# A change to a kernel

A Trainium2 kernel in raw Bass. Each change is traced through the code before it is run; then its result is given, and at the end why.

## The inputs

From the reference program:

~~~python
kernel_name = 'mk_conv_seq_d2_conv_nchw256_r4_1c3e29'
~~~

The reference program's inputs, by name, type and shape:

~~~text
x: float32 [32, 64, 16, 16]
L0_conv_gamma: float32 [64]
L0_conv_beta: float32 [64]
L1_conv_tm1_w: float32 [4, 64, 3, 3]
L1_conv_tm1_b: float32 [4]
L1_conv_tr1_w: float32 [2, 64, 3, 3]
L1_conv_tr1_b: float32 [2]
L1_conv_dcn1_w: float32 [64, 64, 3, 3]
L1_conv_bn1_g: float32 [64]
L1_conv_bn1_b: float32 [64]
L1_conv_tm2_w: float32 [4, 64, 3, 3]
L1_conv_tm2_b: float32 [4]
L1_conv_tr2_w: float32 [2, 64, 3, 3]
L1_conv_tr2_b: float32 [2]
L1_conv_dcn2_w: float32 [64, 64, 3, 3]
L1_conv_bn2_g: float32 [64]
L1_conv_bn2_b: float32 [64]
~~~

## The kernel

This version passes the check below. Parts that the changes do not touch are left out, as marked.

~~~python
from contextlib import ExitStack
from itertools import accumulate
import concourse.bass as bass
from concourse import mybir
F32 = mybir.dt.float32
F16 = mybir.dt.float16
U32 = mybir.dt.uint32
ALU = mybir.AluOpType
ACT = mybir.ActivationFunctionType
P = 128
B, C, H, W = 32, 64, 16, 16
HW = H * W
PAIRS = B // 2
TAPS = 9
HALVES = HW // P
ROWS_PER_CHUNK = P // W
PH, PW = H + 2, W + 2
OFFS = 6
TILE_COLS = 32
TAP_ROWS = 2 * OFFS
ROW_STEP = 10
TAP_ROW = [4 + k for k in range(TAPS)]
CENTRE = TAPS // 2
WC_COLS = (TAPS - 1) * TAP_ROWS + TILE_COLS
SP_TAPS = (4, 1, 7, 3)
POOL_TAPS = (0, 2, 5, 6, 8)
EPS = 1e-5
X_CHUNKS = 4
CHUNK_PAIRS = PAIRS // X_CHUNKS
GROUP = 2
JOIN_PAIRS = (1, 2, 2, 2, 2, 2, 2, 2, 1)
JOINS = [slice(sum(JOIN_PAIRS[:j]), sum(JOIN_PAIRS[:j + 1])) for j in range(len(JOIN_PAIRS))]
BLOCK_TAPS = 3
BLOCKS = TAPS // BLOCK_TAPS
ACT_TAPS = 2
ROW_CODES, COL_CODES, COARSE, REST = slice(0, 8), slice(8, 24), slice(24, 28), slice(28, 32)
FEATS = 32
BLOCK_ROWS = BLOCK_TAPS * FEATS
BLOCK_COLS = BLOCK_TAPS * C
SLOTS = 4
SLICES = HW // C
SLICE_BLOCKS = BLOCKS * SLICES
SPOTS = SLICE_BLOCKS * BLOCK_TAPS
PLACES = 4 * SPOTS
SLICE_PLACES = PLACES // SLICES
PLACE_SCALE = 32.0
ROUND_TO_EVEN_PLACE = PLACE_SCALE * 1.5 * 2.0 ** 24
ROUND_TO_QUARTER = 1.5 * 2.0 ** 21
WEIGHT_UNIT = 2.0 / PLACE_SCALE ** 2
FEAT_OPS = 15
FEAT_OP_NEEDS = {2: 1, 3: 2, 4: 2, 5: 2, 6: 3, 7: 6, 8: 5, 9: 7, 10: 5, 11: 9, 12: 8, 13: 8, 14: 11, 15: 14}
FIRST_OPS, NEXT_OPS = range(1, 8), range(8, FEAT_OPS + 1)
PIXEL_ROWS = (slice(0, 3), slice(P - 3, P))
BN_OPS = 7
CONST_SIZES = dict(ident=P, fold=P, combine=2 * SLICE_PLACES, combine_taps=SLICE_PLACES, combine_pixels=SLICE_PLACES, iota=C, edges=2)
CONST_ENDS = list(accumulate(CONST_SIZES.values()))
CONSTS = {name: (end - size, end) for (name, size), end in zip(CONST_SIZES.items(), CONST_ENDS)}
CONST_COLS = CONST_ENDS[-1]
CODES = 16
CONST16_COLS = 3 * P + CODES
def wait(eng, sem, value):
    if isinstance(value, int) and value <= 0:
        return
    eng.wait_ge(sem, value)
def for_pairs(eng, first, body):
    body(first, 0, 0)
    body(first + 1, 1, 1)
    with eng.Fori(1, PAIRS // 2 - 2) as i:
        body(2 * i + first, 0, None)
        body(2 * i + first + 1, 1, None)
    for t in range(PAIRS - 4, PAIRS):
        body(first + t, t % 2, t)
def program(nc, x, consts, consts16, conv_w, conv_b, dcn_w, vecs, out):
    x_dram = x.rearrange("(t i) c h w -> (i c) t (h w)", i=2)
    out_dram = out.rearrange("(t i) c h w -> (i c) t (h w)", i=2)
    with ExitStack() as ctx:
        def sb(name, shape, dt=F32):
            return ctx.enter_context(nc.sbuf_tensor(name, shape, dt))
        def ps(name, shape, dt=F32):
            return ctx.enter_context(nc.psum_tensor(name, shape, dt))
        def sem(name):
            return ctx.enter_context(nc.semaphore(name))
        xs = sb("xs", [P, PAIRS, HW])
        raw = sb("raw", [P, PAIRS, HW])
        cst = sb("cst", [P, CONST_COLS])
# ... lines 86 to 106 left out
        S = sb("S", [P, 2, HALVES, BLOCK_TAPS, 2 * HW])
        Z = sb("Z", [P, 2, 2, HALVES, BLOCK_COLS])
        lower_sums = sb("lower_sums", [P, HW])
        sums = sb("sums", [P, 2, PAIRS])
        rinv = sb("rinv", [P, PAIRS])
        squares = sb("squares", [P, PAIRS, 2])
        gram_sb = sb("gram_sb", [P, C])
        neg_cos = sb("neg_cos", [P, C])
        top8 = sb("top8", [P, 8])
        top8_at = sb("top8_at", [P, 8], U32)
        partner = sb("partner", [P, 1])
        pick = sb("pick", [P, P])
        pick_t = sb("pick_t", [P, P])
        gmean = sb("gmean", [P, 2, PAIRS])
        gvar = sb("gvar", [P, PAIRS])
# ... lines 122 to 125 left out
        bmv = sb("bmv", [P, 2])
# ... lines 127 to 134 left out
        build_ps = ps("build_ps", [P, BLOCK_TAPS, 512])
        z_ps = ps("z_ps", [P, 2, 512])
        acc_ps = ps("acc_ps", [P, 2, 512])
        side_ps = ps("side_ps", [P, 2, HW])
        ident = cst[:, CONSTS["ident"][0]:CONSTS["ident"][1]]
        fold = cst[:, CONSTS["fold"][0]:CONSTS["fold"][1]]
        combine = cst[:, CONSTS["combine"][0]:CONSTS["combine"][1]]
        combine_taps = cst[:, CONSTS["combine_taps"][0]:CONSTS["combine_taps"][1]]
        combine_pixels = cst[:, CONSTS["combine_pixels"][0]:CONSTS["combine_pixels"][1]]
        edges = cst[:, CONSTS["edges"][0]:CONSTS["edges"][1]]
# ... lines 145 to 147 left out
        iota = cst[:, CONSTS["iota"][0]:CONSTS["iota"][1]]
        taken = feats[:, :, 0:BLOCK_TAPS, :]
        place_ps = side_ps[:, 1, 0:PLACES].rearrange("p (n s k) -> p n s k", s=SLICES, k=4 * BLOCK_TAPS)
        halves = (slice(0, C), slice(C, P))
        xn = raw
        xn_t = S[:, 0, 0, :, :]
        x_in = [sem(f"x_in{i}") for i in range(X_CHUNKS)]
        ident_in = sem("ident_in")
        consts_in = sem("consts_in")
# ... lines 157 to 159 left out
        cleared = sem("cleared")
        stat_step = sem("stat_step")
        sums_ready = sem("sums_ready")
        rinv_step = sem("rinv_step")
        norms = sem("norms")
        setup_dve = sem("setup_dve")
        xn_by_act = sem("xn_by_act")
        xn_by_dve = sem("xn_by_dve")
        xn_turned = sem("xn_turned")
        xn_t_ready = sem("xn_t_ready")
        gram_step = sem("gram_step")
        gstd_ready = sem("gstd_ready")
        norm0_ready = sem("norm0_ready")
# ... lines 173 to 207 left out
        bn_folded = sem("bn_folded")
# ... lines 209 to 215 left out
        def by_taps(T, layer):
            return T - 1 - 2 * layer
        def turned(T):
            return 16 * (T + 1)
        turned_ps = (acc_ps[:, 0, 0:2 * P], acc_ps[:, 1, 0:2 * P])
        def move_taps(eng, taps, shifted):
            for k in taps:
                by = (k // 3 - 1) * W + k % 3 - 1
                rows = slice(TAP_ROW[k], TAP_ROW[k] + (TAP_ROWS - 1) * ROW_STEP + 1, ROW_STEP)
                eng.dma_start(moved[rows, max(0, -by):HW - max(0, by)],
                              conv_sb[rows, max(0, by):HW + min(0, by)]).then_inc(shifted, 16)
        @block.sync
        def _(sp):
            for g in range(X_CHUNKS):
                chunk = slice(g * CHUNK_PAIRS, (g + 1) * CHUNK_PAIRS)
                sp.dma_start(xs[:, chunk, :], x_dram[:, chunk, :]).then_inc(x_in[g], 16)
                if g == 0:
                    sp.dma_start(ident, consts[:, 0:CONSTS["fold"][0]]).then_inc(ident_in, 16)
            sp.wait_ge(x_in[X_CHUNKS - 2], 16)
            sp.dma_start(cst[:, CONSTS["fold"][0]:CONST_COLS], consts[:, CONSTS["fold"][0]:CONST_COLS]).then_inc(consts_in, 16)
            sp.dma_start(cst16[:, :], consts16).then_inc(consts16_in, 16)
            def shift(T, layer, after_places=False):
                sp.wait_ge(masked, by_taps(T, layer))
                sp.sem_inc(turn_gate, 1)
                if after_places:
                    sp.wait_ge(places_done, T)
                move_taps(sp, SP_TAPS, shifted_by_sp)
            def turn_feats(T, parity, first_slice=0):
                sp.wait_ge(feat_step, FEAT_OPS * (T + 1))
                sp.sem_inc(turn_gate, 1)
                wait(sp, built, BLOCKS * (T - 1))
                sp.sem_inc(turn_gate, 1)
                sp.dma_start_transpose(feat_rows[:, parity, first_slice:, :],
                                       feats[:, first_slice:, :, :].rearrange("p n j f -> p (n j f)")).then_inc(feats_turned, 16)
            sp.wait_ge(cleared, 8)
            for rows in PIXEL_ROWS:
                sp.dma_start(moved[rows, :], consts[rows, CONST_COLS:CONST_COLS + HW]).then_inc(pixels_in, 16)
            for layer in range(2):
                first = PAIRS * layer
                turn_feats(first, 0, SLICES)
                shift(first + 2, layer)
                turn_feats(first + 1, 1)
                def body(T, parity, index):
                    if index is None or index < PAIRS - 3:
                        shift(T + 3, layer, index == 0)
                    if index is None or index < PAIRS - 2:
                        turn_feats(T + 2, parity)
                for t in range(PAIRS):
                    body(first + t, t % 2, t)
            for j, pairs in enumerate(JOINS):
                sp.wait_ge(rectified, j + 1)
                sp.dma_start(out_dram[:, pairs, :], raw[:, pairs, :]).then_inc(stored, 16)
            sp.wait_ge(stored, 16 * len(JOINS))
        @block.gpsimd
        def _(pool):
            pool.memset(bc[:, :], 0.0).then_inc(cleared, 1)
            pool.memset(bc_centre[:, :], 0.0).then_inc(cleared, 1)
            pool.memset(pick[:, :], 0.0).then_inc(cleared, 1)
            pool.memset(xpad[0][:, :, :], 0.0).then_inc(cleared, 1)
            pool.memset(xpad[1][:, :, :], 0.0).then_inc(cleared, 1)
            pool.memset(minus2[:, :], -2.0).then_inc(cleared, 1)
            pool.memset(moved[:, :], 0.0).then_inc(cleared, 1)
            pool.memset(feats[:, :, :, :].rearrange("p n j f -> p (n j f)"), 0.0).then_inc(cleared, 1)
            pool.wait_ge(cleared, 2)
            pool.dma_start(wc[:, :, :], conv_w).then_inc(weights_in, 16)
            for i in range(2):
                rows = slice(i * C, (i + 1) * C)
                pool.dma_start(vec[rows, :], vecs).then_inc(weights_in, 16)
                at = TAP_ROW[CENTRE] + i * OFFS * ROW_STEP
                pool.dma_start(bc_centre[at:at + (OFFS - 1) * ROW_STEP + 1:ROW_STEP, :], conv_b).then_inc(weights_in, 16)
                pool.dma_start(bc[i * OFFS:(i + 1) * OFFS, :], conv_b).then_inc(weights_in, 16)
            pool.wait_ge(x_in[X_CHUNKS - 2], 16)
            for i in range(2):
                rows = slice(i * C, (i + 1) * C)
                pool.dma_start(wz[rows, :, 0, :], dcn_w).then_inc(weights_in, 16)
            pool.wait_ge(consts_in, 16)
            pool.wait_ge(weights_in, 16 * 9)
            by_block = wz[:, :, :, :].rearrange("p l h (b t) -> p l h b t", b=BLOCKS)
            act_cols, dve_cols = slice(0, ACT_TAPS * C), slice(ACT_TAPS * C, BLOCK_COLS)
            for layer in range(2):
                pool.tensor_copy(by_block[:, layer, 1, :, act_cols], by_block[:, layer, 0, :, act_cols]).then_inc(wz_ready, 1)
                pool.tensor_scalar(by_block[:, layer, 1, :, dve_cols], by_block[:, layer, 0, :, dve_cols], -1.0, None,
                                   ALU.mult).then_inc(wz_ready, 1)
            def shift(T, layer, after_places=False):
                pool.wait_ge(conv_copied, T + 1)
                pool.sem_inc(mask_gate, 1)
                columns = conv_sb[:, :].rearrange("p (h w) -> p h w", w=W)[:, :, 0:W:W - 1]
                pool.tensor_tensor(columns, columns, edges.unsqueeze(1).broadcast_to([P, H, 2]), ALU.mult).then_inc(masked, 1)
                pool.wait_ge(masked, by_taps(T, layer))
                pool.sem_inc(mask_gate, 1)
                if after_places:
                    pool.wait_ge(places_done, T)
                move_taps(pool, POOL_TAPS, shifted_by_pool)
            def flatten(T, parity):
                wait(pool, padded, T + 1)
                pool.wait_ge(padded_by_dve, T // PAIRS + 1)
                wait(pool, z_done, BLOCKS * (T - 1))
                pool.sem_inc(pool_gate, 1)
                pool.tensor_copy(xflat[parity][:, :].rearrange("p (h w) -> p h w", w=W),
                                 xpad[parity][:, 1:H + 1, 1:W + 1]).then_inc(flattened, 1)
            for layer in range(2):
                first = PAIRS * layer
                if layer == 1:
                    pool.wait_ge(padded, PAIRS)
                    for t in range(PAIRS):
                        pool.tensor_scalar(xs[:, t, :], xs[:, t, :], scale0[:, t:t + 1], shift0[:, t:t + 1],
                                           ALU.mult, ALU.add).then_inc(residual, 1)
                flatten(first, 0)
                flatten(first + 1, 1)
                shift(first + 2, layer)
                def body(T, parity, index):
                    if index == 0:
                        flatten(T + 2, parity)
                    if index < PAIRS - 3:
                        shift(T + 3, layer, index == 0)
                    if 0 < index < PAIRS - 2:
                        flatten(T + 2, parity)
                for t in range(PAIRS):
                    body(first + t, t % 2, t)
        @block.scalar
        def _(act):
            def copy_turned(j):
                act.wait_ge(xn_turned, j + 1)
                if j >= 2:
                    act.wait_ge(gram_step, j - 1)
                act.activation(xn_t[:, j % 2, :], build_ps[:, j % 2, :], ACT.Copy).then_inc(xn_t_ready, 1)
            def norm(g):
                chunk = slice(g * CHUNK_PAIRS, (g + 1) * CHUNK_PAIRS)
                act.wait_ge(stat_step, 4 * (g + 1))
                act.activation(rinv[:, chunk], sums[:, 1, chunk], ACT.Sqrt).then_inc(norms, 1)
            norm(0)
            for g in range(X_CHUNKS - 1):
                act.wait_ge(rinv_step, 2 * (g + 1))
                for t in (g * CHUNK_PAIRS + 2, g * CHUNK_PAIRS + 3):
                    act.activation(xn[:, t, :], xs[:, t, :], ACT.Copy, scale=rinv[:, t:t + 1]).then_inc(xn_by_act, 1)
                norm(g + 1)
                copy_turned(2 * g)
                copy_turned(2 * g + 1)
            copy_turned(PAIRS // 2 - 2)
            copy_turned(PAIRS // 2 - 1)
            act.wait_ge(setup_dve, 12)
            act.activation(gstd[:, :], gvar[:, :], ACT.Sqrt).then_inc(gstd_ready, 1)
            def pad(T, parity, t, layer, lines=H):
                wait(act, conv_done, T - 1)
                wait(act, flattened, T - 1)
                inner = xpad[parity][:, 1:lines + 1, 1:W + 1]
                if layer == 0:
                    act.activation(inner, xs[:, t, 0:lines * W].rearrange("p (h w) -> p h w", w=W), ACT.Identity,
                                   bias=shift0[:, bass.ds(t, 1)], scale=scale0[:, bass.ds(t, 1)]).then_inc(padded, 1)
                else:
                    act.activation(inner, raw[:, t, 0:lines * W].rearrange("p (h w) -> p h w", w=W), ACT.Relu,
                                   bias=bshift[:, 0:1], scale=bscale[:, 0:1]).then_inc(padded, 1)
            def copy_conv(T, layer, bank):
                wait(act, conv_done, T + 1)
                wait(act, places_done, T)
                if bank == 1:
                    for n, copied in ((0, conv_half), (1, conv_copied)):
                        act.activation(conv_sb[:, n * P:(n + 1) * P], acc_ps[:, 1, n * P:(n + 1) * P], ACT.Identity,
                                       bias=bc[:, layer:layer + 1]).then_inc(copied, 1)
                    return
                act.activation(conv_sb[:, :], acc_ps[:, 0, 0:HW], ACT.Identity, bias=bc[:, layer:layer + 1]).then_inc(conv_copied, 1)
            def copy_taps(T, layer, after_shift=False):
                wait(act, conv_done, T + 1)
                if after_shift:
                    wait(act, shifted_by_sp, 16 * len(SP_TAPS) * by_taps(T - 1, layer))
                    wait(act, shifted_by_pool, 16 * len(POOL_TAPS) * by_taps(T - 1, layer))
                else:
                    wait(act, places_done, T)
                act.activation(conv_sb[:, :], side_ps[:, 0, :], ACT.Identity,
                               bias=bc_centre[:, layer:layer + 1]).then_inc(conv_copied, 1)
            def copy_Z(T, parity, b):
                wait(act, z_done, BLOCKS * T + b + 1)
                act.activation(Z[:, (parity + b) % 2, :, :, :].rearrange("p i h c -> p i (h c)"),
                               z_ps[:, :, 0:HALVES * BLOCK_COLS], ACT.Copy).then_inc(z_copied, 1)
            def rectify(T, parity, b, halves_now=(0, 1)):
                wait(act, built, BLOCKS * T + b + 1)
                for half in halves_now:
                    act.activation(S[:, (parity + b) % 2, half, 0:ACT_TAPS, :], build_ps[:, 0:ACT_TAPS, :], ACT.Relu,
                                   bias=minus2[:, :], scale=1.0 if half == 0 else -1.0).then_inc(S_by_act, 1)
            def keep_sums(T):
                wait(act, sampled, BLOCKS * (T + 1))
                wait(act, raw_ready, T)
                act.activation(lower_sums[:, :], acc_ps[:, 1, 0:HW], ACT.Copy).then_inc(lower_kept, 1)
            def keep_crossed(T):
                wait(act, sampled, BLOCKS * T + 1)
                wait(act, raw_ready, T)
                act.activation(lower_sums[:, 0:P], acc_ps[:, 1, 0:P], ACT.Copy).then_inc(lower_kept, 1)
                act.activation(lower_sums[:, P:HW], acc_ps[:, 0, P:HW], ACT.Copy).then_inc(crossed_kept, 1)
            def rectify_first_half(T):
                wait(act, built, BLOCKS * T + 1)
                for j, ready in ((0, first_tap), (1, S_by_act)):
                    act.activation(S[:, 0, 0, j, :], build_ps[:, j, :], ACT.Relu, bias=minus2[:, :]).then_inc(ready, 1)
# ... lines 408 to 460 left out
            for j, pairs in enumerate(JOINS):
                act.wait_ge(joined, j + 1)
                act.activation(raw[:, pairs, :], raw[:, pairs, :], ACT.Relu, bias=bshift[:, 1:2]).then_inc(rectified, 1)
        @block.tensor
        def _(pe):
            pe.wait_ge(ident_in, 16)
            def keep_busy(count):
                for n in range(count):
                    pe.matmul(build_ps[:, BLOCK_TAPS - 1, 0:P], ident, ident, start=True, stop=True, skip_group_check=True)
            keep_busy(10)
            def turn(j):
                if j == PAIRS // 2 - 1:
                    pe.wait_ge(xn_by_dve, 2 * (X_CHUNKS + 1))
                else:
                    pe.wait_ge(xn_by_act if j % 2 else xn_by_dve, 2 * (j // 2 + 1))
                if j >= 2:
                    pe.wait_ge(xn_t_ready, j - 1)
                for i in range(2):
                    for h in range(HALVES):
                        q = 2 * i + h
                        mm = pe.transpose(build_ps[:, j % 2, q * P:(q + 1) * P],
                                          xn[:, 2 * j + i, h * P:(h + 1) * P], ident)
                mm.then_inc(xn_turned, 1)
            def gram(j):
                pe.wait_ge(xn_t_ready, j + 1)
                for q in range(4):
                    for i in range(2):
                        at = q * P + i * C
                        slab = xn_t[:, j % 2, at:at + C]
                        mm = pe.matmul(acc_ps[i * C:(i + 1) * C, 0, 0:C], slab, slab, start=(j == 0 and q == 0),
                                       stop=(j == PAIRS // 2 - 1 and q == 3))
                mm.then_inc(gram_step, 1)
            turn(0)
            for j in range(1, PAIRS // 2):
                turn(j)
                gram(j - 1)
            gram(PAIRS // 2 - 1)
            pe.wait_ge(setup_dve, 1)
            pe.wait_ge(consts_in, 16)
            pe.matmul(side_ps[:, 0, 0:C], fold, gram_sb[:, :], start=True, stop=True).then_inc(gram_step, 1)
            keep_busy(6)
            pe.wait_ge(setup_dve, 8)
            pe.transpose(side_ps[:, 1, 0:P], pick[:, :], ident).then_inc(gram_step, 1)
            pe.wait_ge(setup_dve, 9)
            pe.wait_ge(sums_ready, X_CHUNKS)
            pe.matmul(side_ps[:, 0, 0:2 * PAIRS], pick_t[:, :], sums[:, :, :].rearrange("p a t -> p (a t)"),
                      start=True, stop=True).then_inc(gram_step, 1)
            keep_busy(7)
            pe.wait_ge(weights_in, 16 * 9)
            pe.wait_ge(wz_ready, 4)
            pe.wait_ge(consts16_in, 16)
            def conv(T, parity, layer, out):
                wait(pe, padded, T + 1)
                for k in range(TAPS):
                    dy, dx = k // 3, k % 3
                    for g in range(4) if k == TAPS - 1 else (k % 4,):
                        rows = (slice(g * H // 4, (g + 1) * H // 4) if k == TAPS - 1 else slice(0, H))
                        mm = pe.matmul(out[32 * g:32 * g + 32, rows.start * W:rows.stop * W], wc[:, layer, k * TAP_ROWS:k * TAP_ROWS + TILE_COLS],
                                       xpad[parity][:, rows.start + dy:rows.stop + dy, dx:dx + W],
                                       start=(k < 4), stop=(k == TAPS - 1), skip_group_check=True)
                mm.then_inc(conv_done, 1)
            def conv_taps(T, parity, layer, places_read):
                wait(pe, padded, T + 1)
                wait(pe, feat_step, FEAT_OPS * places_read + 1)
                pe.sem_inc(pe_gate, 1)
                for i in range(2):
                    mm = pe.matmul(side_ps[halves[i], 0, :], wc[halves[i], layer, WC_COLS:WC_COLS + C],
                                   xpad[parity][halves[i], 1:H + 1, 1:W + 1], start=True, stop=True)
                mm.then_inc(conv_done, 1)
            def places_of_taps(T, layer):
                wait(pe, shifted_by_sp, 16 * len(SP_TAPS) * by_taps(T, layer))
                wait(pe, shifted_by_pool, 16 * len(POOL_TAPS) * by_taps(T, layer))
                pe.sem_inc(pe_gate, 1)
                for n in range(SLICES):
                    for i in range(2):
                        mm = pe.matmul(place_ps[halves[i], :, n, :], moved[halves[i], n * C:(n + 1) * C],
                                       combine_taps[halves[i], :], start=True, stop=True)
                mm.then_inc(places_done, 1)
            def turn_first(T):
                wait(pe, feat_step, FEAT_OPS * (T + 1))
                wait(pe, raw_ready, T)
                for n in range(SLICES):
                    mm = pe.matmul(turned_ps[n // 2][:, n % 2 * P:(n % 2 + 1) * P],
                                   feats[:, n, :, :].rearrange("p j f -> p (j f)"), ident16, start=True, stop=True)
                mm.then_inc(first_turned, 1)
            def places_of_pixels(T):
                wait(pe, feat_step, FEAT_OPS * (T - 1) + 1)
                pe.sem_inc(pe_gate, 1)
                for n in range(SLICES):
                    for i in range(2):
                        pe.matmul(place_ps[halves[i], :, n, :], moved[halves[i], n * C:(n + 1) * C],
                                  combine_pixels[halves[i], :], start=(n == 0), stop=False, skip_group_check=True)
# ... lines 553 to 642 left out
            for layer in range(2):
# ... lines 644 to 703 left out
                if layer == 0:
                    keep_busy(4)
                pe.wait_ge(bn_dve, BN_OPS * layer + 1)
                pe.matmul(side_ps[:, 1, 0:2], fold, bmv[:, :], start=True, stop=True).then_inc(bn_folded, 1)
                if layer == 0:
                    keep_busy(6)
        @block.vector
        def _(dve):
            def normalise(g, part):
                chunk = slice(g * CHUNK_PAIRS, (g + 1) * CHUNK_PAIRS)
                if part == 0:
                    dve.wait_ge(norms, g + 1)
                    dve.tensor_scalar(rinv[:, chunk], rinv[:, chunk], 1e-12, None, ALU.max).then_inc(rinv_step, 1)
                elif part == 1:
                    dve.wait_ge(rinv_step, 2 * g + 1)
                    dve.reciprocal(rinv[:, chunk], rinv[:, chunk]).then_inc(rinv_step, 1)
                else:
                    dve.wait_ge(rinv_step, 2 * g + 2)
                    for t in ((chunk.start + part - 2,) if g < X_CHUNKS - 1 else
                              (chunk.start + 2 * part - 4, chunk.start + 2 * part - 3)):
                        dve.tensor_scalar(xn[:, t, :], xs[:, t, :], rinv[:, t:t + 1], None, ALU.mult).then_inc(xn_by_dve, 1)
            for g in range(X_CHUNKS):
                chunk = slice(g * CHUNK_PAIRS, (g + 1) * CHUNK_PAIRS)
                dve.wait_ge(x_in[g], 16)
                for n in range(CHUNK_PAIRS):
                    ins = dve.bn_stats(bstats[:, chunk.start + n, :], xs[:, chunk.start + n, :])
                    if n == CHUNK_PAIRS - 1:
                        ins.then_inc(stat_step, 1)
                    if g >= 1:
                        normalise(g - 1, n)
                parts = bstats[:, chunk, :].rearrange("p t (e s) -> p t e s", e=2)
                dve.wait_ge(stat_step, 4 * g + 1)
                dve.tensor_tensor(squares[:, chunk, :], parts[:, :, :, 1], parts[:, :, :, 1], ALU.mult).then_inc(stat_step, 1)
                dve.wait_ge(stat_step, 4 * g + 2)
                dve.scalar_tensor_tensor(out=squares[:, chunk, :], in0=squares[:, chunk, :], scalar=HW / 2.0,
                                         in1=parts[:, :, :, 2], op0=ALU.mult, op1=ALU.add).then_inc(stat_step, 1)
                dve.wait_ge(stat_step, 4 * g + 3)
                dve.tensor_tensor(sums[:, 1, chunk], squares[:, chunk, 0], squares[:, chunk, 1], ALU.add).then_inc(stat_step, 1)
                dve.tensor_tensor(sums[:, 0, chunk], parts[:, :, 0, 1], parts[:, :, 1, 1], ALU.add).then_inc(sums_ready, 1)
            for part in range(4):
                normalise(X_CHUNKS - 1, part)
            dve.wait_ge(gram_step, PAIRS // 2)
            dve.tensor_scalar(gram_sb[:, :], acc_ps[:, 0, 0:C], 1.0 / B, None, ALU.mult).then_inc(setup_dve, 1)
            dve.wait_ge(consts_in, 16)
            dve.wait_ge(gram_step, PAIRS // 2 + 1)
            dve.tensor_copy(neg_cos[:, :], side_ps[:, 0, 0:C]).then_inc(setup_dve, 1)
            dve.wait_ge(setup_dve, 2)
            dve.scalar_tensor_tensor(out=neg_cos[:, :], in0=neg_cos[:, :], scalar=-1.0, in1=neg_cos[:, :],
                                     op0=ALU.mult, op1=ALU.min).then_inc(setup_dve, 1)
            dve.wait_ge(setup_dve, 3)
            dve.max(top8[:, :], neg_cos[:, :]).then_inc(setup_dve, 1)
            dve.wait_ge(setup_dve, 4)
            dve.max_index(top8_at[:, :], top8[:, :], neg_cos[:, :]).then_inc(setup_dve, 1)
            dve.wait_ge(setup_dve, 5)
            dve.tensor_copy(partner[:, :], top8_at[:, GROUP - 1:GROUP]).then_inc(setup_dve, 1)
            dve.wait_ge(setup_dve, 6)
            dve.wait_ge(cleared, 8)
            for i in range(2):
                rows = slice(i * C, (i + 1) * C)
                dve.tensor_scalar(pick[rows, rows], iota[rows, :], partner[rows, :], None, ALU.is_equal).then_inc(setup_dve, 1)
            dve.wait_ge(ident_in, 16)
            dve.wait_ge(gram_step, PAIRS // 2 + 2)
            dve.tensor_tensor(pick_t[:, :], side_ps[:, 1, 0:P], ident, ALU.add).then_inc(setup_dve, 1)
            dve.wait_ge(gram_step, PAIRS // 2 + 3)
            dve.tensor_scalar(gmean[:, 0, :], side_ps[:, 0, 0:PAIRS], -HW / 2.0 / (GROUP * HW), None, ALU.mult)
            dve.tensor_scalar(gmean[:, 1, :], side_ps[:, 0, PAIRS:2 * PAIRS], 1.0 / (GROUP * HW), None,
                              ALU.mult).then_inc(setup_dve, 1)
            dve.wait_ge(setup_dve, 10)
            dve.tensor_tensor(gvar[:, :], gmean[:, 0, :], gmean[:, 0, :], ALU.mult).then_inc(setup_dve, 1)
            dve.wait_ge(setup_dve, 11)
            dve.scalar_tensor_tensor(out=gvar[:, :], in0=gmean[:, 1, :], scalar=EPS, in1=gvar[:, :],
                                     op0=ALU.add, op1=ALU.subtract).then_inc(setup_dve, 1)
            dve.wait_ge(gstd_ready, 1)
            dve.reciprocal(gstd[:, :], gstd[:, :]).then_inc(setup_dve, 1)
            dve.wait_ge(setup_dve, 13)
            dve.wait_ge(weights_in, 16 * 9)
            dve.tensor_scalar(scale0[:, :], gstd[:, :], vec[:, 0:1], None, ALU.mult).then_inc(setup_dve, 1)
            dve.tensor_tensor(shift0[:, :], gmean[:, 0, :], gstd[:, :], ALU.mult).then_inc(setup_dve, 1)
            dve.wait_ge(setup_dve, 15)
            dve.tensor_scalar(shift0[:, :], shift0[:, :], vec[:, 0:1], vec[:, 1:2], ALU.mult, ALU.add).then_inc(norm0_ready, 1)
            def features(T, ops, layer, conv_ahead=False):
                done = FEAT_OPS * T
# ... lines 786 to 844 left out
            def rectify(T, parity, b):
                wait(dve, built, BLOCKS * T + b + 1)
                slot = (parity + b) % 2
                dve.tensor_scalar(S[:, slot, 0, ACT_TAPS, :], build_ps[:, ACT_TAPS, :], -2.0, 0.0,
                                  ALU.add, ALU.max).then_inc(S_by_dve, 1)
                dve.tensor_scalar(S[:, slot, 1, ACT_TAPS, :], build_ps[:, ACT_TAPS, :], 2.0, 0.0,
                                  ALU.add, ALU.min).then_inc(S_by_dve, 1)
            def keep_sums(T, t):
                wait(dve, sampled, BLOCKS * (T + 1))
                dve.tensor_copy(raw[:, t, :], acc_ps[:, 0, 0:HW]).then_inc(upper_kept, 1)
                wait(dve, upper_kept, T + 1)
                wait(dve, lower_kept, T + 1)
                dve.tensor_tensor(raw[:, t, :], raw[:, t, :], lower_sums[:, :], ALU.add).then_inc(raw_ready, 1)
# ... lines 858 to 869 left out
            def statistics(T, t):
                wait(dve, raw_ready, T + 1)
                dve.bn_stats(bstats[:, t, :], raw[:, t, :]).then_inc(stats_ready, 1)
            dve.wait_ge(consts16_in, 16)
            dve.wait_ge(cleared, 8)
            for layer in range(2):
# ... lines 876 to 921 left out
                dve.wait_ge(stats_ready, (PAIRS + 1) * (layer + 1))
                dve.bn_aggr(bmv[:, :], bstats[:, :, :].rearrange("p t s -> p (t s)")).then_inc(bn_dve, 1)
                dve.wait_ge(bn_folded, layer + 1)
                dve.scalar_tensor_tensor(out=mean_off[:, :], in0=side_ps[:, 1, 0:1], scalar=-0.5, in1=bmv[:, 0:1],
                                         op0=ALU.mult, op1=ALU.add).then_inc(bn_dve, 1)
                dve.tensor_scalar(half_var[:, :], side_ps[:, 1, 1:2], 0.5, EPS, ALU.mult, ALU.add).then_inc(bn_dve, 1)
                dve.tensor_scalar(minus_mean[:, :], side_ps[:, 1, 0:1], -0.5, None, ALU.mult).then_inc(bn_dve, 1)
                dve.wait_ge(bn_dve, done + 3)
                dve.scalar_tensor_tensor(out=batch_var[:, :], in0=mean_off[:, :], scalar=mean_off[:, :],
                                         in1=half_var[:, :], op0=ALU.mult, op1=ALU.add).then_inc(bn_dve, 1)
                dve.wait_ge(bn_std, layer + 1)
                dve.reciprocal(rstd[:, :], batch_std[:, :]).then_inc(bn_dve, 1)
                dve.wait_ge(bn_dve, done + 6)
                dve.tensor_scalar(bscale[:, layer:layer + 1], rstd[:, :], vec[:, 2 * layer + 2:2 * layer + 3], None,
                                  ALU.mult).then_inc(bn_dve, 1)
                dve.wait_ge(bn_dve, done + 7)
                dve.scalar_tensor_tensor(out=bshift[:, layer:layer + 1], in0=bscale[:, layer:layer + 1],
                                         scalar=minus_mean[:, :], in1=vec[:, 2 * layer + 3:2 * layer + 4],
                                         op0=ALU.mult, op1=ALU.add).then_inc(bn_ready, 1)
            dve.wait_ge(bn_ready, 2)
            for pairs in JOINS:
                dve.wait_ge(residual, pairs.stop)
                dve.scalar_tensor_tensor(out=raw[:, pairs, :], in0=raw[:, pairs, :], scalar=bscale[:, 1:2],
                                         in1=xs[:, pairs, :], op0=ALU.mult, op1=ALU.add).then_inc(joined, 1)
def shape_constants():
    import numpy as np
    part = np.arange(P)
    c = np.zeros((P, CONST_COLS + HW), np.float32)
    def put(name, a):
        c[:, CONSTS[name][0]:CONSTS[name][1]] = a
    put("ident", np.eye(P))
    put("fold", part[:, None] % C == part[None, :] % C)
    taps = np.arange(TAPS).reshape(BLOCKS, BLOCK_TAPS, 1)
    sums = np.zeros((OFFS, BLOCKS, BLOCK_TAPS, 2, 2), np.float32)
    for axis in range(2):
# ... lines 957 to 960 left out
    combine = np.zeros((P, 2, SLICE_PLACES), np.float32)
# ... lines 962 to 976 left out
    for rows in PIXEL_ROWS:
# ... lines 978 to 982 left out
    edges = np.ones((P, 2), np.float32)
# ... lines 984 to 1003 left out
        at = j % 2 * P
        c16[j * FEATS:(j + 1) * FEATS, at:at + P] = m
    return c, c16
def kernel(**inputs):
# ... lines 1008 to 1011 left out
    consts, consts16 = shape_constants()
# ... lines 1013 to 1027 left out
    for name, v in (("x", a["x"]), ("consts", consts), ("consts16", consts16), ("conv_w", conv_w), ("conv_b", conv_b),
# ... lines 1029 to 1031 left out
        args.append(nc.dram_tensor(f"in_{name}", v.shape, mybir.dt.from_np(v.dtype), kind="ExternalInput").ap())
    args.append(nc.dram_tensor("out_0", (B, C, H, W), F32, kind="ExternalOutput").ap())
# ... lines 1034 to 1036 left out
~~~

## The check

Each version is built for the chip and then run in the instruction-level simulator with its race detector on. The run must end, and the outputs must be finite and agree with the reference within bounds. A version can fail by a data race, a semaphore race, a deadlock, NaN or inf, wrong values, a read of memory that it has not written, or a refusal by the build. The simulator fills memory that was never written with NaN and refuses most reads of bytes that still belong to an earlier tile. The race detector takes semaphore waits and drains, with what follows from them, as order. Queue order serves between TensorE's matmuls and transposes, except in the row-tile case below; on another engine it does not order a compute instruction's write after an earlier compute instruction's read, whatever the distance. It also counts as data races, when nothing orders them, two engines on one PSUM bank and 32-partition quadrant, reads included; two matmuls from different row tiles of one tiling mode into one bank and quadrant; and two Pool instructions in which different Q7 cores both read or both write the same 16 partitions, the cores being counted from each operand's start partition. A wait on an engine's compute instruction covers its earlier compute instructions. Most reads of SBUF or PSUM bytes last written under another tensor's name are refused, padding included.

## Change 1, to the kernel above

~~~diff
--- before.py
+++ after.py
@@ -52,7 +52,7 @@
 FIRST_OPS, NEXT_OPS = range(1, 8), range(8, FEAT_OPS + 1)
 PIXEL_ROWS = (slice(0, 3), slice(P - 3, P))
 BN_OPS = 7
-CONST_SIZES = dict(ident=P, fold=P, combine=2 * SLICE_PLACES, combine_taps=SLICE_PLACES, combine_pixels=SLICE_PLACES, iota=C, edges=2)
+CONST_SIZES = dict(ident=P, combine=2 * SLICE_PLACES, combine_taps=SLICE_PLACES, combine_pixels=SLICE_PLACES, iota=C, edges=2)
 CONST_ENDS = list(accumulate(CONST_SIZES.values()))
 CONSTS = {name: (end - size, end) for (name, size), end in zip(CONST_SIZES.items(), CONST_ENDS)}
 CONST_COLS = CONST_ENDS[-1]
@@ -110,7 +110,8 @@
         sums = sb("sums", [P, 2, PAIRS])
         rinv = sb("rinv", [P, PAIRS])
         squares = sb("squares", [P, PAIRS, 2])
-        gram_sb = sb("gram_sb", [P, C])
+        fold = sb("fold", [P, P])
+        ident_by_count = sb("ident_by_count", [P, C])
         neg_cos = sb("neg_cos", [P, C])
         top8 = sb("top8", [P, 8])
         top8_at = sb("top8_at", [P, 8], U32)
@@ -137,7 +138,6 @@
         acc_ps = ps("acc_ps", [P, 2, 512])
         side_ps = ps("side_ps", [P, 2, HW])
         ident = cst[:, CONSTS["ident"][0]:CONSTS["ident"][1]]
-        fold = cst[:, CONSTS["fold"][0]:CONSTS["fold"][1]]
         combine = cst[:, CONSTS["combine"][0]:CONSTS["combine"][1]]
         combine_taps = cst[:, CONSTS["combine_taps"][0]:CONSTS["combine_taps"][1]]
         combine_pixels = cst[:, CONSTS["combine_pixels"][0]:CONSTS["combine_pixels"][1]]
@@ -149,8 +149,8 @@
         taken = feats[:, :, 0:BLOCK_TAPS, :]
         place_ps = side_ps[:, 1, 0:PLACES].rearrange("p (n s k) -> p n s k", s=SLICES, k=4 * BLOCK_TAPS)
         halves = (slice(0, C), slice(C, P))
-        xn = raw
-        xn_t = S[:, 0, 0, :, :]
+        x_t = [S[:, 0, j // 2, j % 2, :] for j in range(4)]
+        dots = raw[:, :, 0:C]
         x_in = [sem(f"x_in{i}") for i in range(X_CHUNKS)]
         ident_in = sem("ident_in")
         consts_in = sem("consts_in")
@@ -163,10 +163,12 @@
         rinv_step = sem("rinv_step")
         norms = sem("norms")
         setup_dve = sem("setup_dve")
-        xn_by_act = sem("xn_by_act")
-        xn_by_dve = sem("xn_by_dve")
-        xn_turned = sem("xn_turned")
-        xn_t_ready = sem("xn_t_ready")
+        folds_made = sem("folds_made")
+        x_turned = sem("x_turned")
+        x_t_ready = sem("x_t_ready")
+        gram_done = sem("gram_done")
+        rinv_rows = sem("rinv_rows")
+        scaled_dots = sem("scaled_dots")
         gram_step = sem("gram_step")
         gstd_ready = sem("gstd_ready")
         norm0_ready = sem("norm0_ready")
@@ -218,6 +220,7 @@
         def turned(T):
             return 16 * (T + 1)
         turned_ps = (acc_ps[:, 0, 0:2 * P], acc_ps[:, 1, 0:2 * P])
+        turn_banks = ((build_ps[:, 0, :], build_ps[:, 1, :]), (build_ps[:, 2, :], z_ps[:, 0, :]))
         def move_taps(eng, taps, shifted):
             for k in taps:
                 by = (k // 3 - 1) * W + k % 3 - 1
@@ -230,9 +233,9 @@
                 chunk = slice(g * CHUNK_PAIRS, (g + 1) * CHUNK_PAIRS)
                 sp.dma_start(xs[:, chunk, :], x_dram[:, chunk, :]).then_inc(x_in[g], 16)
                 if g == 0:
-                    sp.dma_start(ident, consts[:, 0:CONSTS["fold"][0]]).then_inc(ident_in, 16)
+                    sp.dma_start(ident, consts[:, 0:CONSTS["combine"][0]]).then_inc(ident_in, 16)
             sp.wait_ge(x_in[X_CHUNKS - 2], 16)
-            sp.dma_start(cst[:, CONSTS["fold"][0]:CONST_COLS], consts[:, CONSTS["fold"][0]:CONST_COLS]).then_inc(consts_in, 16)
+            sp.dma_start(cst[:, CONSTS["combine"][0]:CONST_COLS], consts[:, CONSTS["combine"][0]:CONST_COLS]).then_inc(consts_in, 16)
             sp.dma_start(cst16[:, :], consts16).then_inc(consts16_in, 16)
             def shift(T, layer, after_places=False):
                 sp.wait_ge(masked, by_taps(T, layer))
@@ -284,6 +287,12 @@
                 at = TAP_ROW[CENTRE] + i * OFFS * ROW_STEP
                 pool.dma_start(bc_centre[at:at + (OFFS - 1) * ROW_STEP + 1:ROW_STEP, :], conv_b).then_inc(weights_in, 16)
                 pool.dma_start(bc[i * OFFS:(i + 1) * OFFS, :], conv_b).then_inc(weights_in, 16)
+            pool.wait_ge(ident_in, 16)
+            for i in range(2):
+                rows = halves[i]
+                pool.tensor_scalar(ident_by_count[rows, :], ident[rows, rows], 1.0 / B, None, ALU.mult).then_inc(folds_made, 1)
+                pool.tensor_copy(fold[rows, :].rearrange("p (c n) -> p c n", c=2),
+                                 ident[rows, rows].unsqueeze(1).broadcast_to([C, 2, C])).then_inc(folds_made, 1)
             pool.wait_ge(x_in[X_CHUNKS - 2], 16)
             for i in range(2):
                 rows = slice(i * C, (i + 1) * C)
@@ -335,25 +344,19 @@
         @block.scalar
         def _(act):
             def copy_turned(j):
-                act.wait_ge(xn_turned, j + 1)
-                if j >= 2:
-                    act.wait_ge(gram_step, j - 1)
-                act.activation(xn_t[:, j % 2, :], build_ps[:, j % 2, :], ACT.Copy).then_inc(xn_t_ready, 1)
+                act.wait_ge(x_turned, j + 1)
+                if j >= 4:
+                    act.wait_ge(gram_done, j // 2 - 1)
+                act.activation(x_t[j % 4], turn_banks[j // 2 % 2][j % 2], ACT.Copy).then_inc(x_t_ready, 1)
             def norm(g):
                 chunk = slice(g * CHUNK_PAIRS, (g + 1) * CHUNK_PAIRS)
                 act.wait_ge(stat_step, 4 * (g + 1))
                 act.activation(rinv[:, chunk], sums[:, 1, chunk], ACT.Sqrt).then_inc(norms, 1)
-            norm(0)
-            for g in range(X_CHUNKS - 1):
-                act.wait_ge(rinv_step, 2 * (g + 1))
-                for t in (g * CHUNK_PAIRS + 2, g * CHUNK_PAIRS + 3):
-                    act.activation(xn[:, t, :], xs[:, t, :], ACT.Copy, scale=rinv[:, t:t + 1]).then_inc(xn_by_act, 1)
-                norm(g + 1)
+            for g in range(X_CHUNKS):
                 copy_turned(2 * g)
                 copy_turned(2 * g + 1)
-            copy_turned(PAIRS // 2 - 2)
-            copy_turned(PAIRS // 2 - 1)
-            act.wait_ge(setup_dve, 12)
+                norm(g)
+            act.wait_ge(setup_dve, 10)
             act.activation(gstd[:, :], gvar[:, :], ACT.Sqrt).then_inc(gstd_ready, 1)
             def pad(T, parity, t, layer, lines=H):
                 wait(act, conv_done, T - 1)
@@ -466,42 +469,63 @@
             pe.wait_ge(ident_in, 16)
             def keep_busy(count):
                 for n in range(count):
-                    pe.matmul(build_ps[:, BLOCK_TAPS - 1, 0:P], ident, ident, start=True, stop=True, skip_group_check=True)
-            keep_busy(10)
-            def turn(j):
-                if j == PAIRS // 2 - 1:
-                    pe.wait_ge(xn_by_dve, 2 * (X_CHUNKS + 1))
+                    pe.matmul(side_ps[:, 1, 0:P], ident, ident, start=True, stop=True, skip_group_check=True)
+            def turn(g):
+                pe.wait_ge(x_in[g], 16)
+                if g >= 2:
+                    pe.wait_ge(x_t_ready, 2 * (g - 1))
+                for j in range(2):
+                    for i in range(2):
+                        for h in range(HALVES):
+                            q = 2 * i + h
+                            mm = pe.transpose(turn_banks[g % 2][j][:, q * P:(q + 1) * P],
+                                              xs[:, CHUNK_PAIRS * g + 2 * j + i, h * P:(h + 1) * P], ident)
+                    mm.then_inc(x_turned, 1)
+            def gram(g):
+                if g >= 2:
+                    pe.wait_ge(scaled_dots, CHUNK_PAIRS * (g - 1))
+                for n in range(CHUNK_PAIRS):
+                    if n % 2 == 0:
+                        pe.wait_ge(x_t_ready, 2 * g + n // 2 + 1)
+                    for h in range(HALVES):
+                        for i in range(2):
+                            at = (n % 2 * HALVES + h) * P + i * C
+                            slab = x_t[(2 * g + n // 2) % 4][:, at:at + C]
+                            mm = pe.matmul(acc_ps[halves[i], g % 2, n * C:(n + 1) * C], slab, slab,
+                                           start=(h == 0), stop=(h == HALVES - 1))
+                mm.then_inc(gram_done, 1)
+            def spread_rinv(g):
+                pe.wait_ge(rinv_step, 2 * (g + 1))
+                if g == 0:
+                    pe.wait_ge(folds_made, 4)
                 else:
-                    pe.wait_ge(xn_by_act if j % 2 else xn_by_dve, 2 * (j // 2 + 1))
-                if j >= 2:
-                    pe.wait_ge(xn_t_ready, j - 1)
-                for i in range(2):
-                    for h in range(HALVES):
-                        q = 2 * i + h
-                        mm = pe.transpose(build_ps[:, j % 2, q * P:(q + 1) * P],
-                                          xn[:, 2 * j + i, h * P:(h + 1) * P], ident)
-                mm.then_inc(xn_turned, 1)
-            def gram(j):
-                pe.wait_ge(xn_t_ready, j + 1)
-                for q in range(4):
+                    pe.wait_ge(scaled_dots, CHUNK_PAIRS * g)
+                for n in range(CHUNK_PAIRS):
+                    t = CHUNK_PAIRS * g + n
                     for i in range(2):
-                        at = q * P + i * C
-                        slab = xn_t[:, j % 2, at:at + C]
-                        mm = pe.matmul(acc_ps[i * C:(i + 1) * C, 0, 0:C], slab, slab, start=(j == 0 and q == 0),
-                                       stop=(j == PAIRS // 2 - 1 and q == 3))
-                mm.then_inc(gram_step, 1)
+                        mm = pe.matmul(z_ps[halves[i], 1, n * C:(n + 1) * C], rinv[halves[i], t:t + 1].broadcast_to([C, C]),
+                                       ident_by_count[halves[i], :], start=True, stop=True)
+                mm.then_inc(rinv_rows, 1)
+            def fold_dots(g):
+                for n in range(CHUNK_PAIRS):
+                    t = CHUNK_PAIRS * g + n
+                    pe.wait_ge(scaled_dots, t + 1)
+                    mm = pe.matmul(side_ps[:, 0, 0:C], fold[:, :], dots[:, t, :], start=(t == 0), stop=(t == PAIRS - 1))
+                return mm
             turn(0)
-            for j in range(1, PAIRS // 2):
-                turn(j)
-                gram(j - 1)
-            gram(PAIRS // 2 - 1)
-            pe.wait_ge(setup_dve, 1)
-            pe.wait_ge(consts_in, 16)
-            pe.matmul(side_ps[:, 0, 0:C], fold, gram_sb[:, :], start=True, stop=True).then_inc(gram_step, 1)
+            gram(0)
+            keep_busy(2)
+            for g in range(1, X_CHUNKS):
+                turn(g)
+                spread_rinv(g - 1)
+                gram(g)
+                fold_dots(g - 1)
+            spread_rinv(X_CHUNKS - 1)
+            fold_dots(X_CHUNKS - 1).then_inc(gram_step, 1)
             keep_busy(6)
-            pe.wait_ge(setup_dve, 8)
+            pe.wait_ge(setup_dve, 6)
             pe.transpose(side_ps[:, 1, 0:P], pick[:, :], ident).then_inc(gram_step, 1)
-            pe.wait_ge(setup_dve, 9)
+            pe.wait_ge(setup_dve, 7)
             pe.wait_ge(sums_ready, X_CHUNKS)
             pe.matmul(side_ps[:, 0, 0:2 * PAIRS], pick_t[:, :], sums[:, :, :].rearrange("p a t -> p (a t)"),
                       start=True, stop=True).then_inc(gram_step, 1)
@@ -704,7 +728,7 @@
                 if layer == 0:
                     keep_busy(4)
                 pe.wait_ge(bn_dve, BN_OPS * layer + 1)
-                pe.matmul(side_ps[:, 1, 0:2], fold, bmv[:, :], start=True, stop=True).then_inc(bn_folded, 1)
+                pe.matmul(side_ps[:, 1, 0:2], fold[:, :], bmv[:, :], start=True, stop=True).then_inc(bn_folded, 1)
                 if layer == 0:
                     keep_busy(6)
         @block.vector
@@ -714,14 +738,17 @@
                 if part == 0:
                     dve.wait_ge(norms, g + 1)
                     dve.tensor_scalar(rinv[:, chunk], rinv[:, chunk], 1e-12, None, ALU.max).then_inc(rinv_step, 1)
-                elif part == 1:
+                else:
                     dve.wait_ge(rinv_step, 2 * g + 1)
                     dve.reciprocal(rinv[:, chunk], rinv[:, chunk]).then_inc(rinv_step, 1)
-                else:
-                    dve.wait_ge(rinv_step, 2 * g + 2)
-                    for t in ((chunk.start + part - 2,) if g < X_CHUNKS - 1 else
-                              (chunk.start + 2 * part - 4, chunk.start + 2 * part - 3)):
-                        dve.tensor_scalar(xn[:, t, :], xs[:, t, :], rinv[:, t:t + 1], None, ALU.mult).then_inc(xn_by_dve, 1)
+            def scale_dots(g, n):
+                t = CHUNK_PAIRS * g + n
+                if n == 0:
+                    dve.wait_ge(rinv_step, 2 * (g + 1))
+                    dve.wait_ge(gram_done, g + 1)
+                    dve.wait_ge(rinv_rows, g + 1)
+                dve.scalar_tensor_tensor(out=dots[:, t, :], in0=acc_ps[:, g % 2, n * C:(n + 1) * C], scalar=rinv[:, t:t + 1],
+                                         in1=z_ps[:, 1, n * C:(n + 1) * C], op0=ALU.mult, op1=ALU.mult).then_inc(scaled_dots, 1)
             for g in range(X_CHUNKS):
                 chunk = slice(g * CHUNK_PAIRS, (g + 1) * CHUNK_PAIRS)
                 dve.wait_ge(x_in[g], 16)
@@ -729,57 +756,62 @@
                     ins = dve.bn_stats(bstats[:, chunk.start + n, :], xs[:, chunk.start + n, :])
                     if n == CHUNK_PAIRS - 1:
                         ins.then_inc(stat_step, 1)
-                    if g >= 1:
+                    if g >= 1 and n < 2:
                         normalise(g - 1, n)
                 parts = bstats[:, chunk, :].rearrange("p t (e s) -> p t e s", e=2)
                 dve.wait_ge(stat_step, 4 * g + 1)
                 dve.tensor_tensor(squares[:, chunk, :], parts[:, :, :, 1], parts[:, :, :, 1], ALU.mult).then_inc(stat_step, 1)
+                if g >= 1:
+                    scale_dots(g - 1, 0)
                 dve.wait_ge(stat_step, 4 * g + 2)
                 dve.scalar_tensor_tensor(out=squares[:, chunk, :], in0=squares[:, chunk, :], scalar=HW / 2.0,
                                          in1=parts[:, :, :, 2], op0=ALU.mult, op1=ALU.add).then_inc(stat_step, 1)
+                if g >= 1:
+                    scale_dots(g - 1, 1)
                 dve.wait_ge(stat_step, 4 * g + 3)
                 dve.tensor_tensor(sums[:, 1, chunk], squares[:, chunk, 0], squares[:, chunk, 1], ALU.add).then_inc(stat_step, 1)
+                if g >= 1:
+                    scale_dots(g - 1, 2)
+                    scale_dots(g - 1, 3)
                 dve.tensor_tensor(sums[:, 0, chunk], parts[:, :, 0, 1], parts[:, :, 1, 1], ALU.add).then_inc(sums_ready, 1)
-            for part in range(4):
+            for part in range(2):
                 normalise(X_CHUNKS - 1, part)
-            dve.wait_ge(gram_step, PAIRS // 2)
-            dve.tensor_scalar(gram_sb[:, :], acc_ps[:, 0, 0:C], 1.0 / B, None, ALU.mult).then_inc(setup_dve, 1)
+            for n in range(CHUNK_PAIRS):
+                scale_dots(X_CHUNKS - 1, n)
             dve.wait_ge(consts_in, 16)
-            dve.wait_ge(gram_step, PAIRS // 2 + 1)
-            dve.tensor_copy(neg_cos[:, :], side_ps[:, 0, 0:C]).then_inc(setup_dve, 1)
+            dve.wait_ge(gram_step, 1)
+            dve.scalar_tensor_tensor(out=neg_cos[:, :], in0=side_ps[:, 0, 0:C], scalar=-1.0, in1=side_ps[:, 0, 0:C],
+                                     op0=ALU.mult, op1=ALU.min).then_inc(setup_dve, 1)
+            dve.wait_ge(setup_dve, 1)
+            dve.max(top8[:, :], neg_cos[:, :]).then_inc(setup_dve, 1)
             dve.wait_ge(setup_dve, 2)
-            dve.scalar_tensor_tensor(out=neg_cos[:, :], in0=neg_cos[:, :], scalar=-1.0, in1=neg_cos[:, :],
-                                     op0=ALU.mult, op1=ALU.min).then_inc(setup_dve, 1)
+            dve.max_index(top8_at[:, :], top8[:, :], neg_cos[:, :]).then_inc(setup_dve, 1)
             dve.wait_ge(setup_dve, 3)
-            dve.max(top8[:, :], neg_cos[:, :]).then_inc(setup_dve, 1)
+            dve.tensor_copy(partner[:, :], top8_at[:, GROUP - 1:GROUP]).then_inc(setup_dve, 1)
             dve.wait_ge(setup_dve, 4)
-            dve.max_index(top8_at[:, :], top8[:, :], neg_cos[:, :]).then_inc(setup_dve, 1)
-            dve.wait_ge(setup_dve, 5)
-            dve.tensor_copy(partner[:, :], top8_at[:, GROUP - 1:GROUP]).then_inc(setup_dve, 1)
-            dve.wait_ge(setup_dve, 6)
             dve.wait_ge(cleared, 8)
             for i in range(2):
                 rows = slice(i * C, (i + 1) * C)
                 dve.tensor_scalar(pick[rows, rows], iota[rows, :], partner[rows, :], None, ALU.is_equal).then_inc(setup_dve, 1)
             dve.wait_ge(ident_in, 16)
-            dve.wait_ge(gram_step, PAIRS // 2 + 2)
+            dve.wait_ge(gram_step, 2)
             dve.tensor_tensor(pick_t[:, :], side_ps[:, 1, 0:P], ident, ALU.add).then_inc(setup_dve, 1)
-            dve.wait_ge(gram_step, PAIRS // 2 + 3)
+            dve.wait_ge(gram_step, 3)
             dve.tensor_scalar(gmean[:, 0, :], side_ps[:, 0, 0:PAIRS], -HW / 2.0 / (GROUP * HW), None, ALU.mult)
             dve.tensor_scalar(gmean[:, 1, :], side_ps[:, 0, PAIRS:2 * PAIRS], 1.0 / (GROUP * HW), None,
                               ALU.mult).then_inc(setup_dve, 1)
-            dve.wait_ge(setup_dve, 10)
+            dve.wait_ge(setup_dve, 8)
             dve.tensor_tensor(gvar[:, :], gmean[:, 0, :], gmean[:, 0, :], ALU.mult).then_inc(setup_dve, 1)
-            dve.wait_ge(setup_dve, 11)
+            dve.wait_ge(setup_dve, 9)
             dve.scalar_tensor_tensor(out=gvar[:, :], in0=gmean[:, 1, :], scalar=EPS, in1=gvar[:, :],
                                      op0=ALU.add, op1=ALU.subtract).then_inc(setup_dve, 1)
             dve.wait_ge(gstd_ready, 1)
             dve.reciprocal(gstd[:, :], gstd[:, :]).then_inc(setup_dve, 1)
-            dve.wait_ge(setup_dve, 13)
+            dve.wait_ge(setup_dve, 11)
             dve.wait_ge(weights_in, 16 * 9)
             dve.tensor_scalar(scale0[:, :], gstd[:, :], vec[:, 0:1], None, ALU.mult).then_inc(setup_dve, 1)
             dve.tensor_tensor(shift0[:, :], gmean[:, 0, :], gstd[:, :], ALU.mult).then_inc(setup_dve, 1)
-            dve.wait_ge(setup_dve, 15)
+            dve.wait_ge(setup_dve, 13)
             dve.tensor_scalar(shift0[:, :], shift0[:, :], vec[:, 0:1], vec[:, 1:2], ALU.mult, ALU.add).then_inc(norm0_ready, 1)
             def features(T, ops, layer, conv_ahead=False):
                 done = FEAT_OPS * T
@@ -950,7 +982,6 @@
     def put(name, a):
         c[:, CONSTS[name][0]:CONSTS[name][1]] = a
     put("ident", np.eye(P))
-    put("fold", part[:, None] % C == part[None, :] % C)
     taps = np.arange(TAPS).reshape(BLOCKS, BLOCK_TAPS, 1)
     sums = np.zeros((OFFS, BLOCKS, BLOCK_TAPS, 2, 2), np.float32)
     for axis in range(2):
~~~

### Trace

1. The hunks in order.
- `CONST_SIZES` loses `fold`; `combine` now starts at column 128.
- `gram_sb` goes. `fold` [128,128] and `ident_by_count` [128,64] become SBUF tensors.
- `x_t` gives four slots in `S`; `dots` is a view of `raw`.
- Semaphores: four `xn_*` are removed. `folds_made`, `x_turned`, `x_t_ready`, `gram_done`, `rinv_rows`, `scaled_dots` are added.
- `turn_banks` uses build_ps banks 0, 1, 2 and z_ps bank 0.
- SP: the two constant DMAs split at `combine`.
- Pool: four instructions make `ident_by_count` and `fold`.
- ACT: copies over four slots; `norm(g)` after them; `setup_dve` wait 10.
- PE: `keep_busy` moves from build_ps bank 2 to `side_ps[:, 1, 0:P]`; new `turn`, `gram`, `spread_rinv`, `fold_dots`.
- DVE: `scale_dots`; a direct `neg_cos` from PSUM; `setup_dve` renumbered.
- The host `fold` constant is removed.

2. Constants. The first DMA fills columns 0 to 127 and the second fills 128 onward. `fold` is written by Pool: rows 0:64 get two copies of the 64-wide identity, and rows 64:128 get `ident[64:128, 64:128]` twice. That equals `part % C` equality. `ident_by_count` holds identity/32. PE waits `folds_made` 4 in `spread_rinv(0)`, before its first use of either. The values are right and written in time.

3. SBUF growth: `fold` 512 bytes plus `ident_by_count` 256, minus `gram_sb` 256 and minus 512 of `cst`, is zero per partition. Space is unchanged.

4. Does the four-slot ring overrun? Copy j=4 writes slot 0 and waits `gram_done` 4//2-1 = 1, the end of `gram(0)`, which read slots 0 and 1. Copy j=7 waits 2, which is `gram(1)`. `turn(2)` reuses build_ps banks 0 and 1 after `x_t_ready` 2, and `turn(3)` reuses bank 2 and z_ps bank 0 after `x_t_ready` 4. Each wait names the last reader.

5. Do `gram` groups clear one another? `start=(h == 0)` for n=1 clears bits of the bank, but group n=0 has already issued both h matmuls. The two halves i use different quadrants. Each group holds only two matmuls, so a later clear costs no sum. Bank g%2 is reused at g=2 after `scaled_dots` 4, and at g=3 after 8.

6. `spread_rinv(g)`: out[m,n] = sum over k of rinv[k]·ident[k,n]/32 = rinv[n]/32. z_ps bank 1 is rewritten after `scaled_dots` 4g. The two row tiles write different quadrants. This holds.

7. Deadlock? For g=1, DVE runs normalise(0, 0) and (0, 1), which need `norms` 1; ACT gives that after copies 0 and 1 and `stat_step` 4. `rinv_step` 2 frees `spread_rinv(0)`, whose `rinv_rows` 1 frees `scale_dots(0, 0)`. ACT `norm(1)` needs `stat_step` 8, reached once those dots are done. The middle trip g=2 repeats this: `turn(2)`, `rinv_step` 4, `gram(2)` on `x_t_ready` 5 and 6. At the end, DVE normalises chunk 3 after ACT `norm(3)` on `stat_step` 16. No cycle appears.

8. `setup_dve` count: neg_cos 1, max 2, max_index 3, partner 4, pick 5 and 6, pick_t 7, gmean 8, gvar 9 and 10, gstd 11, scale0 12, shift0 13. PE waits 6 and 7, ACT waits 10, DVE waits 11 and 13. All match. `gram_step` runs 1, 2, 3 likewise.

9. Are the operands legal? `scale_dots` has `in0=acc_ps[...]` and `in1=z_ps[...]`, two PSUM tensor inputs. The new `neg_cos` takes side_ps twice. The Trainium skill's PSUM page says a VectorE instruction may take at most one tensor input from PSUM, and that with two the second reads as zeros with no error. On the chip the dots would then be zero and the partner wrong. Whether the build refuses this is not settled by any printed line.

10. Pool: `ident_by_count[64:128, :]` and `fold[64:128, ...]` start at partition 64. Counted from the operand's start, cores 0 to 3 write partitions 64 to 127. The memset of `feats` starts at 0, so cores 4 to 7 write those partitions. Between them Pool waits only `cleared` 2 and `ident_in`; neither covers memsets 3 to 8. By the check's rule this is an unordered Pool pair, a data race.

11. Where does `keep_busy` now land? `side_ps` is [P, 2, 256] in fp32, 2048 bytes per partition: one bank. With build_ps 3, z_ps 2 and acc_ps 2 it makes the eighth. So `side_ps[:, 0, ...]` and `side_ps[:, 1, ...]` share a bank. `keep_busy(2)` precedes the first `fold_dots`, so it harms no sum.

12. After the loop PE issues `fold_dots(X_CHUNKS - 1).then_inc(gram_step, 1)` and then `keep_busy(6)` with no wait between: six matmuls writing `side_ps[:, 1, 0:P]` on all four quadrants. DVE waits `gram_step` 1 and reads `side_ps[:, 0, 0:C]` for `neg_cos`. That wait covers the fold only, not the six later matmuls. The next PE wait, `setup_dve` 6, comes after them. So nothing orders a TensorE write and a VectorE read of one bank and quadrant. The Trainium skill's PSUM page calls that a collision whatever the columns, and the check counts it as a race.

13. Could another wait close it? The only semaphore DVE meets between is `consts_in`, a DMA. Before the change `keep_busy` wrote build_ps bank 2, apart from side_ps. The third use repeats the fault: `keep_busy(7)` follows `gram_step` 3, on which DVE reads `side_ps[:, 0, 0:PAIRS]` for `gmean`.

14. Weighing. The bank conflict of step 12 is present on every schedule and follows from shapes and waits alone; the Pool pair of step 10 points the same way and comes earlier. The two-PSUM-input operands of step 9 could make the build refuse first, or yield wrong values, but that rests on unseen builder behaviour. The forecast is a data race.

Verdict before the run: it fails with a data race (chance of passing: 3 in 100).

### Result

The version was refused by the build.

~~~text
AssertionError: scalar_tensor_tensor: in0 and in1 cannot both be in PSUM; an instruction reads at most one non-scalar input from PSUM (copy one to SBUF first)
  line 1065, in kernel: program(nc, *args)
  line 734, in program: @block.vector
  line 765, in _: scale_dots(g - 1, 0)
  line 750, in scale_dots: dve.scalar_tensor_tensor(out=dots[:, t, :], in0=acc_ps[:, g % 2, n * C:(n + 1) * C], scalar=rinv[:, t:t + 1],
~~~

## Trying a fix

Step 9: the refused `in0` is `acc_ps`, `in1` is `z_ps`, reached through `scale_dots(g - 1, 0)`; `neg_cos` repeats the slip with `side_ps` twice. One input of each must be copied to SBUF. The conflicts of steps 10 and 12 wait behind this refusal, so both are mended.

~~~diff
--- before.py
+++ after.py
@@ -152,4 +152,5 @@
         x_t = [S[:, 0, j // 2, j % 2, :] for j in range(4)]
         dots = raw[:, :, 0:C]
+        rinv_across = raw[:, :, C:2 * C]
         x_in = [sem(f"x_in{i}") for i in range(X_CHUNKS)]
         ident_in = sem("ident_in")
@@ -170,4 +171,5 @@
         rinv_rows = sem("rinv_rows")
         scaled_dots = sem("scaled_dots")
+        psum_kept = sem("psum_kept")
         gram_step = sem("gram_step")
         gstd_ready = sem("gstd_ready")
@@ -289,4 +291,5 @@
                 pool.dma_start(bc[i * OFFS:(i + 1) * OFFS, :], conv_b).then_inc(weights_in, 16)
             pool.wait_ge(ident_in, 16)
+            pool.wait_ge(cleared, 8)
             for i in range(2):
                 rows = halves[i]
@@ -294,4 +297,5 @@
                 pool.tensor_copy(fold[rows, :].rearrange("p (c n) -> p c n", c=2),
                                  ident[rows, rows].unsqueeze(1).broadcast_to([C, 2, C])).then_inc(folds_made, 1)
+            pool.wait_ge(folds_made, 4)
             pool.wait_ge(x_in[X_CHUNKS - 2], 16)
             for i in range(2):
@@ -470,5 +474,5 @@
             def keep_busy(count):
                 for n in range(count):
-                    pe.matmul(side_ps[:, 1, 0:P], ident, ident, start=True, stop=True, skip_group_check=True)
+                    pe.matmul(build_ps[:, BLOCK_TAPS - 1, 0:P], ident, ident, start=True, stop=True, skip_group_check=True)
             def turn(g):
                 pe.wait_ge(x_in[g], 16)
@@ -748,6 +752,9 @@
                     dve.wait_ge(gram_done, g + 1)
                     dve.wait_ge(rinv_rows, g + 1)
+                    dve.tensor_copy(rinv_across[:, t:t + CHUNK_PAIRS, :],
+                                    z_ps[:, 1, 0:CHUNK_PAIRS * C].rearrange("p (n c) -> p n c", c=C)).then_inc(psum_kept, 1)
+                    dve.wait_ge(psum_kept, g + 1)
                 dve.scalar_tensor_tensor(out=dots[:, t, :], in0=acc_ps[:, g % 2, n * C:(n + 1) * C], scalar=rinv[:, t:t + 1],
-                                         in1=z_ps[:, 1, n * C:(n + 1) * C], op0=ALU.mult, op1=ALU.mult).then_inc(scaled_dots, 1)
+                                         in1=rinv_across[:, t, :], op0=ALU.mult, op1=ALU.mult).then_inc(scaled_dots, 1)
             for g in range(X_CHUNKS):
                 chunk = slice(g * CHUNK_PAIRS, (g + 1) * CHUNK_PAIRS)
@@ -781,5 +788,7 @@
             dve.wait_ge(consts_in, 16)
             dve.wait_ge(gram_step, 1)
-            dve.scalar_tensor_tensor(out=neg_cos[:, :], in0=side_ps[:, 0, 0:C], scalar=-1.0, in1=side_ps[:, 0, 0:C],
+            dve.tensor_copy(neg_cos[:, :], side_ps[:, 0, 0:C]).then_inc(psum_kept, 1)
+            dve.wait_ge(psum_kept, X_CHUNKS + 1)
+            dve.scalar_tensor_tensor(out=neg_cos[:, :], in0=neg_cos[:, :], scalar=-1.0, in1=neg_cos[:, :],
                                      op0=ALU.mult, op1=ALU.min).then_inc(setup_dve, 1)
             dve.wait_ge(setup_dve, 1)
~~~

Both operations now read at most one PSUM tensor, and `psum_kept` orders each copy before its use. `rinv_across` takes idle columns of `raw`, so SBUF does not grow. `keep_busy` returns to `build_ps` bank 2, whose last copy `gram(3)` awaited. The waits on `cleared` 8 and `folds_made` 4 separate the Pool cores. The main risk is a refusal of the step-0 stationary operand in `spread_rinv`, or a conflict in lines left out. Chance of passing: 77 in 100.

The patched version passed the check.

The run confirms that the refusal is gone and that the check now passes; the patched version was not run on a chip. The patch cures the fault. It gives up the direct read of `z_ps` in `scale_dots`, both direct reads of `side_ps` for `neg_cos`, and making `fold` before the memsets finish. The waits on `cleared` and `folds_made` and the move of `keep_busy` were not tested alone, so no run shows that each is needed; the rules stated under the check call for all three. The try's "conflict in lines left out" was a guess, and the run showed none. That the columns of `raw` are idle also rests in part on lines left out, for which only the pass speaks.

## Why change 1 failed

The deciding rule is the limit on VectorE inputs from PSUM, given by the build and by the Trainium skill's PSUM page. A scalar operand does not count, but `rinv[:, t:t + 1]` is in SBUF and was never the issue.

Before the change the first evacuation, into `gram_sb`, had one PSUM input, and `neg_cos` was copied out by `tensor_copy` before it was used twice.

On a chip. The build refuses this version, so no program exists and nothing reaches a chip.

The trace in hindsight. Step 9 found the operands and cited the right limit, then left open "Whether the build refuses this". Step 14 ranked a race above it. A race needs a built program, so a forbidden operand comes first. The forecast of a data race was wrong.

The other faults were not run in the failing version, and the patched version mends both. For step 10, `pool.wait_ge(cleared, 8)` now precedes the half-partition instructions. The trace missed the other side: in the failing version nothing made Pool wait for them before the full-partition `by_block` copies, and `pool.wait_ge(folds_made, 4)` now does. For steps 12 and 13, `keep_busy` writes `build_ps[:, BLOCK_TAPS - 1, 0:P]` again, away from the `side_ps` bank that DVE reads there. Step 13 stopped at the third use: in the failing version `keep_busy(6)` after `bn_folded` in layer 0 also wrote `side_ps[:, 1, 0:P]`, over the two columns that DVE then reads for `mean_off`, `half_var` and `minus_mean`.

To carry over. When a change adds or alters a VectorE instruction with two tensor inputs, check the memory of both: at most one may be in PSUM. The build refuses a pair like the one here before any race can show.
